# A change to a kernel

A Trainium2 kernel in raw Bass. Each change is traced through the code before it is run; then its result is given, and at the end why.

## The inputs

From the reference program:

~~~python
kernel_name = 'mk_vit_tower_cls_d1_tok_img768_r4_34ed23'
~~~

The reference program's inputs, by name, type and shape:

~~~text
x: float32 [16, 128, 128, 3]
cls_tok: float32 [1, 1, 192]
L0_tok_W: float32 [768, 192]
L0_tok_b: float32 [192]
L0_attn_Wq: float32 [12, 192, 16]
L0_attn_Wk: float32 [12, 192, 16]
L0_attn_Wv: float32 [12, 192, 16]
L0_attn_bq: float32 [12, 16]
L0_attn_bk: float32 [12, 16]
L0_attn_bv: float32 [12, 16]
L0_attn_Wo: float32 [192, 192]
L0_attn_bo: float32 [192]
L0_ffn_slot_params: float32 [192, 8, 4]
L0_ffn_scale: float32 []
L0_ffn_W_down: float32 [8, 192, 24]
L0_ffn_b_down: float32 [8, 24]
L0_ffn_W_up: float32 [8, 24, 192]
L0_ffn_b_up: float32 [8, 192]
~~~

## The kernel

This version passes the check below. Parts that the changes do not touch are left out, as marked.

~~~python
from contextlib import ExitStack
import concourse.bass as bass
from concourse import mybir
F32 = mybir.dt.float32
BF16 = mybir.dt.bfloat16
ALU = mybir.AluOpType
ACT = mybir.ActivationFunctionType
AX = mybir.AxisListType
B, NPATCH, D, PIX = 16, 64, 192, 768
HEADS, HD = 12, 16
TOK = NPATCH + 1
EXPERTS, SLOTS, HID = 8, 4, 24
NS = EXPERTS * SLOTS
PAIRS = B // 2
KC = 2
DC = D // KC
PC = PIX // 128
QW = 32
NG = EXPERTS // 4
RG = DC // 32
HP = HEADS // 2
VW = 2 * HD + 2
SC = 2 * TOK
GROUPS = B // 4
EARLY_IMAGES = B - 4
SM_SCALE = HD ** -0.5
LN_EPS = 1e-5
L2_EPS = 1e-6
MASKED = -1e30
FIELDS_A = [("cls", D), ("btok", D), ("bq", KC), ("bk", KC), ("scale", 1)]
FIELDS_B = [("wq", KC * D), ("wk", KC * D), ("wv", KC * D)]
FIELDS_D = [("bo", D), ("bv", D)]
FIELDS_C = [("wo", KC * D), ("slots", KC * NS), ("wdown", KC * EXPERTS * QW), ("wup", NG * D), ("bdown", NG), ("bup", D)]
def width(fields):
    return sum(n for _, n in fields)
def offsets(fields):
    at, out = 0, {}
    for name, n in fields:
        out[name] = (at, n)
        at += n
    return out
def vit_tower_kernel(nc, xt, wtok, pack_a, pack_b, pack_d, pack_c, out_tok, out_cls):
    with ExitStack() as ctx:
        def sb(name, shape, dt=F32):
            return ctx.enter_context(nc.sbuf_tensor(name, shape, dt))
        def sem(name):
            return ctx.enter_context(nc.semaphore(name))
        ident = sb("ident", [128, 128])
# ... lines 49 to 52 left out
        head_mask = sb("head_mask", [DC, 2])
        block_mask = sb("block_mask", [128, 2, NS])
        expert_mask = sb("expert_mask", [128, 4])
        cls_row_mask = sb("cls_row_mask", [128, GROUPS, B])
        powers = sb("powers", [128, 3])
        halves = sb("halves", [DC, KC, SLOTS])
        var_scale = sb("var_scale", [128, 2])
        var_shift = sb("var_shift", [128, 2])
        wt = sb("wt", [128, PC, D])
        pa = sb("pa", [128, width(FIELDS_A)])
        pb = sb("pb", [DC + 1, width(FIELDS_B)])
        pc = sb("pc", [128, width(FIELDS_C)])
        pd = sb("pd", [128, width(FIELDS_D)])
        def field(name):
            for tile, fields in ((pa, FIELDS_A), (pb, FIELDS_B), (pc, FIELDS_C), (pd, FIELDS_D)):
                if name in offsets(fields):
                    a, n = offsets(fields)[name]
                    return tile[:, a:a + n]
        cls_in, b_tok, b_o, b_v = field("cls"), field("btok"), field("bo"), field("bv")
        b_q, b_k, slot_scale = field("bq"), field("bk"), field("scale")
        w_q = field("wq").rearrange("p (k n) -> p k n", k=KC)
        w_k = field("wk").rearrange("p (k n) -> p k n", k=KC)
        w_v = field("wv").rearrange("p (k n) -> p k n", k=KC)
        w_o = field("wo")[0:DC].rearrange("p (k n) -> p k n", k=KC)
        slots_in = field("slots")[0:DC].rearrange("p (k n) -> p k n", k=KC)
        w_down = field("wdown")[0:DC].rearrange("p (k e h) -> p k e h", k=KC, e=EXPERTS)
        w_up = field("wup").rearrange("p (g n) -> p g n", g=NG)
        b_down, b_up = field("bdown"), field("bup")
        slot_sq = sb("slot_sq", [DC, KC, NS])
        slot_ss = sb("slot_ss", [DC, KC, SLOTS])
        slot_inv = sb("slot_inv", [DC, KC, SLOTS])
        slot_dirs = sb("slot_dirs", [DC, KC, 2, NS])
        xt_first = sb("xt_first", [128, PC, 128])
        xt_next = sb("xt_next", [128, PC, 128])
# ... lines 87 to 129 left out
        cls_ln_t = sb("cls_ln_t", [DC + 1, KC, 128])
# ... lines 131 to 147 left out
        idle = sb("idle", [128, 2 * 128], BF16)
        table = sb("table", [128, 4])
        s_ps = ctx.enter_context(nc.psum_tensor("s_ps", [128, RG, 512], F32))
        q_ps, k_ps, t_ps, o_ps, w_ps = (
            ctx.enter_context(nc.psum_tensor(n, [128, 512], F32)) for n in ("q_ps", "k_ps", "t_ps", "o_ps", "w_ps"))
        hid_ps = s_ps[:, 0, :]
        ys_bank = [s_ps[:, 1, :], s_ps[:, 2, :], s_ps[:, 1, :], s_ps[:, 2, :]]
        y_bank = [t_ps, k_ps, q_ps]
        yc_ps = o_ps
        in_next, in_a, in_b, in_c, in_d = (sem(n) for n in ("in_next", "in_a", "in_b", "in_c", "in_d"))
        in_first, in_wt = [sem("in_first_0"), sem("in_first_1")], [sem("in_wt_0"), sem("in_wt_1")]
        const_a, idle_ready, ones_ready, zeros_ready = (
            sem(n) for n in ("const_a", "idle_ready", "ones_ready", "zeros_ready"))
        head_mask_ready, bias_turned, bias_rows, slot_step, slot_inv_ready = (
            sem(n) for n in ("head_mask_ready", "bias_turned", "bias_rows", "slot_step", "slot_inv_ready"))
        cls_step, cls_key_ready, cls_attn_ready, cls_col_ready, cc_step = (
            sem(n) for n in ("cls_step", "cls_key_ready", "cls_attn_ready", "cls_col_ready", "cc_step"))
        (tok_done, ln1t_done, q_done, k_done, v_done, s_done, pt_done, pv_done, ot_done, wo_done, xnt_done,
         ll_done, dc_done, xx_done) = (sem(n) for n in (
             "tok_done", "ln1t_done", "q_done", "k_done", "v_done", "s_done", "pt_done", "pv_done", "ot_done",
             "wo_done", "xnt_done", "ll_done", "dc_done", "xx_done"))
        (h_ready, ln1_step, ln1_ready, hbo_ready, ln1t_ready, q_ready, k_ready, v_ready, smax_ready, ssub_ready,
         probs_ready, pt_ready, psum_ready, pinv_ready, ctx_ready, ctxt_ready, h1_ready, ln2_step, xn_ready,
         xrel_ready, xnt_ready, cmax_ready, dmax_ready, cexp_ready, dexp_ready, cinv_ready, dinv_ready, comb_ready,
         disp_ready, combt_ready, dispt_ready, slots_ready) = (sem(n) for n in (
             "h_ready", "ln1_step", "ln1_ready", "hbo_ready", "ln1t_ready", "q_ready", "k_ready", "v_ready",
             "smax_ready", "ssub_ready", "probs_ready", "pt_ready", "psum_ready", "pinv_ready", "ctx_ready",
# ... lines 175 to 181 left out
        SLOT_STEPS = 6
        WAIT_INPUTS, WAIT_COPY, WAIT_SOFTMAX, WAIT_NORM2 = 15, 4, 8, 8
        IDENT, POWERS, GROUP_MASK, CAUSAL, BLOCKS, SLOT_MASK, EXPERT_MASK, CONSTANTS = 2, 5, 8, 12, 15, 18, 21, 26
# ... lines 185 to 187 left out
        CLS = {name: i + 1 for i, name in enumerate(names)}
        names = "logits max exp inv comb turned rows".split()
        CC = {name: i + 1 for i, name in enumerate(names)}
        def has(eng, s, n):
            if n > 0:
                eng.wait_ge(s, n)
        def rows_of(k):
            return slice(0, DC + k)
        PC_PARTS = [slice(0, PC // 2), slice(PC // 2, PC)]
        block = ctx.enter_context(nc.Block())
        @block.sync
        def _(sp):
            for i, part in enumerate(PC_PARTS):
                sp.dma_start(wt[:, part, :], wtok[:, part, :]).then_inc(in_wt[i], 16)
            sp.dma_start(xt_next[:, :, :], xt[1]).then_inc(in_next, 16)
            sp.dma_start(pb[0:DC, :], pack_b).then_inc(in_b, 16)
            sp.dma_start(pd[:, :], pack_d).then_inc(in_d, 16)
            sp.dma_start(pc[:, :], pack_c).then_inc(in_c, 16)
            for p in range(2, PAIRS):
                sp.wait_ge(tok_done, p)
                sp.dma_start(xt_next[:, :, :], xt[p]).then_inc(in_next, 16)
            for first, end in ((0, 3), (3, PAIRS - 2), (PAIRS - 1, PAIRS)):
                sp.wait_ge(y_ready, end)
                sp.dma_start(out_tok[:, first:end, :], h_all[:, first:end, :]).then_inc(out_sp, 16)
            sp.wait_ge(yc_ready, 1)
            sp.dma_start(out_cls, cls_out[:, :]).then_inc(out_sp, 16)
            sp.wait_ge(out_sp, 16 * 4)
        @block.gpsimd
        def _(pool):
            made = [0]
            def then(instruction):
                made[0] += 1
                instruction.then_inc(const_a, 1)
                pool.wait_ge(const_a, made[0])
            def keep(tile, compare, fill, base, pattern, channel):
                then(pool.affine_select(out=tile, in_=tile, compare_op=compare, fill=fill, base=base,
                                        pattern=pattern, channel_multiplier=channel))
# ... lines 225 to 248 left out
            def late_masks():
                then(pool.memset(expert_mask[:, :], 1.0))
                keep(expert_mask[:, :], ALU.is_ge, 0.0, 0, [[-QW, 4]], 1)
                keep(expert_mask[:, :], ALU.is_ge, 0.0, QW - 1, [[QW, 4]], -1)
                assert made[0] == EXPERT_MASK
                then(pool.memset(cls_row_mask[:, :, :], 1.0))
                for b in range(4):
                    keep(cls_row_mask[NS * b:NS * b + NS], ALU.is_equal, 0.0, -b, [[-4, GROUPS], [1, B]], 0)
                assert made[0] == CONSTANTS
            def power(dst, src, exponents, step, n):
                pool.wait_ge(step, n)
                pool.tensor_tensor(dst, src, exponents, ALU.pow).then_inc(step, 1)
            def norm1_power(p):
                power(ln1_rstd[:, 1:2], ln1_rstd[:, 0:1], powers[:, 0:1], ln1_step, LN1_STEPS * p + 3)
            def residual(p):
                pool.wait_ge(ln1_ready, p + 1)
                if p == 0:
                    pool.wait_ge(cls_step, CLS["attn"])
                pool.tensor_tensor(h_all[:, p, :], h_all[:, p, :], cls_attn[:, :], ALU.add).then_inc(hbo_ready, 1)
            def norm2_powers(p):
                power(ln2_s[:, 2:4], ln2_s[:, 0:2], powers[:, 1:3], ln2_step, LN2_STEPS * p + 3)
            def relative(p):
                pool.wait_ge(xn_ready, p + 1)
                has(pool, xx_done, p - 1)
                if p == 0:
                    pool.wait_ge(cls_step, CLS["xn"])
                pool.tensor_tensor(xn_rel[p % 2][:, :], xn[:, :], cls_xn[:, :], ALU.subtract).then_inc(xrel_ready, 1)
# ... lines 276 to 292 left out
        def _(pe):
            mm, tr = pe.matmul, pe.transpose
            def two_transposes(dst, src):
                for kc in range(KC):
                    last = tr(dst[0:DC, kc * 128:(kc + 1) * 128], src[:, kc * DC:(kc + 1) * DC], ident[:, :])
                return last
            def two_chunks(dst, lhs, rhs, first=True):
                for kc in range(KC):
                    last = mm(dst, lhs(kc), rhs(kc), start=first and kc == 0, stop=kc == KC - 1)
                return last
            def keep_clock(n, bank):
                for _ in range(n):
                    mm(bank[:, 0:2 * 128], idle[:, 0:128], idle[:, :], start=True, stop=True)
            def turn_biases():
                pe.wait_ge(in_a, 16)
                for i, bias in enumerate((b_q, b_k)):
                    for m in range(KC):
                        at = i * D + m * DC
                        last = tr(w_ps[0:1, at:at + DC], bias[0:DC, m:m + 1], ident[0:DC, 0:DC])
                last.then_inc(bias_turned, 1)
            def cls_turned(src, step):
                pe.wait_ge(cls_step, CLS[step] - 1)
                two_transposes(w_ps, src).then_inc(cls_step, 1)
            def cls_key():
                pe.wait_ge(cls_step, CLS["ln_t"])
                for m in range(KC):
                    last = two_chunks(w_ps[0:DC, m * 128:m * 128 + 32],
                                      lambda k: w_k[rows_of(k), k, m * DC:(m + 1) * DC],
                                      lambda k: cls_ln_t[rows_of(k), k, 0:32])
                last.then_inc(cls_step, 1)
            def cls_value():
                pe.wait_ge(cls_step, CLS["key"])
                two_chunks(w_ps[:, 0:D], lambda k: cls_ln_t[0:DC, k, :], lambda k: w_v[0:DC, k, :]).then_inc(cls_step, 1)
            def cls_projection():
                pe.wait_ge(in_c, 16)
                pe.wait_ge(cls_step, CLS["v_t"])
                two_chunks(w_ps[:, 0:D], lambda k: cls_v_t[:, k, :], lambda k: w_o[:, k, :]).then_inc(cls_step, 1)
            def cls_logits():
                pe.wait_ge(cls_step, CLS["xn_t"])
                pe.wait_ge(slot_step, SLOT_STEPS)
                two_chunks(w_ps[0:64, 0:NS], lambda k: cls_xn_t[:, k, 0:64], lambda k: slot_dirs[:, k, 0, :])\
                    .then_inc(cc_step, 1)
            def turn_cls_weights():
                pe.wait_ge(cc_step, CC["comb"])
                tr(w_ps[:, 0:64], cc[:, :, :].rearrange("p b s -> p (b s)"), ident[0:64, 0:64]).then_inc(cc_step, 1)
            def queries_and_keys(p):
                pe.wait_ge(ln1t_ready, p + 1)
                has(pe, q_ready, p)
                has(pe, dexp_ready, p - 2)
                for m in range(KC):
                    last = two_chunks(q_ps[0:DC, m * 128:(m + 1) * 128],
                                      lambda k: w_q[rows_of(k), k, m * DC:(m + 1) * DC],
                                      lambda k: ln1_t[p % 2][rows_of(k), k, :])
                last.then_inc(q_done, 1)
                has(pe, v_ready, p)
                for m in range(KC):
                    last = two_chunks(k_ps[0:DC, m * 128:(m + 1) * 128],
                                      lambda k: w_k[rows_of(k), k, m * DC:(m + 1) * DC],
                                      lambda k: ln1_t[p % 2][rows_of(k), k, :])
                last.then_inc(k_done, 1)
            def embedding(p, bank, first=False):
                if not first:
                    pe.wait_ge(in_next, 16 * p)
                if p == 2:
                    pe.wait_ge(ln1t_ready, 1)
                if p > 2:
                    pe.wait_ge(ln1t_ready, p)
                x = xt_first if first else xt_next
                for c in range(PC):
                    for i, part in enumerate(PC_PARTS):
                        if first and c == part.start:
                            pe.wait_ge(in_wt[i], 16)
                            pe.wait_ge(in_first[i], 16)
                    last = mm(bank[:, 0:D], x[:, c, :], wt[:, c, :], start=c == 0, stop=c == PC - 1)
                last.then_inc(tok_done, 1)
            def turn_norm1(p, bank):
                pe.wait_ge(ln1_ready, p + 1)
                two_transposes(bank, ln1).then_inc(ln1t_done, 1)
            def values(p):
                pe.wait_ge(k_ready, p + 1)
                for b in range(2):
                    for k in range(KC):
                        for e in range(2):
                            heads = w_v[0:DC, k, :].rearrange("p (i e d) -> p e i d", e=2, d=HD)[:, e]
                            last = mm(k_ps[64 * e:64 * e + 64, b * DC:(b + 1) * DC], ln1_t[p % 2][0:DC, k, 64 * b:64 * b + 64],
                                      heads, start=k == 0, stop=k == KC - 1, skip_group_check=True)
                last.then_inc(v_done, 1)
            def masks(p):
                if p == 0:
                    pe.wait_ge(const_a, CAUSAL)
                has(pe, ssub_ready, 2 * p)
                has(pe, pt_ready, 2 * p)
                for r in range(RG):
                    for b in range(2):
                        mm(s_ps[64 * b:64 * b + 64, r, 0:2 * SC], ident_b[:, 64 * b:64 * b + 64],
                           causal[:, :, :].rearrange("p m j -> p (m j)"), start=True, stop=False,
                           skip_group_check=True)
# ... lines 390 to 402 left out
            def turn_probs(p):
                for g, groups in enumerate((range(0, 1), range(1, RG))):
                    pe.wait_ge(probs_ready, 2 * p + g + 1)
                    for r in groups:
                        for m in range(KC):
                            at = (r - groups.start) * 2 + m
                            last = tr(s_ps[:, g, at * 128:(at + 1) * 128], probs[:, r, m, 1:1 + 128], ident[:, :])
                    last.then_inc(pt_done, 1)
            def context(p, bank):
                pe.wait_ge(pt_ready, 2 * p + 2)
                pe.wait_ge(v_ready, p + 1)
# ... lines 414 to 422 left out
                last.then_inc(pv_done, 1)
            def turn_context(p, bank):
                pe.wait_ge(ctx_ready, p + 1)
                two_transposes(bank, ctx_n).then_inc(ot_done, 1)
            def projection(p, bank):
                pe.wait_ge(ctxt_ready, p + 1)
                two_chunks(bank[:, 0:D], lambda k: ctx_t[:, k, :], lambda k: w_o[:, k, :]).then_inc(wo_done, 1)
            def turn_norm2(p, bank):
                pe.wait_ge(xn_ready, p + 1)
                two_transposes(bank, xn).then_inc(xnt_done, 1)
            def logits_by_token(p):
                pe.wait_ge(xnt_ready, p + 1)
                pe.wait_ge(q_ready, min(p + 3, PAIRS))
                has(pe, dexp_ready, p)
                if p == 0:
                    pe.wait_ge(cls_step, CLS["xn_t"])
                    pe.wait_ge(const_a, SLOT_MASK)
                    pe.wait_ge(slot_step, SLOT_STEPS)
                two_chunks(q_ps[:, 0:NS], lambda k: xn_t[:, k, 0:128], lambda k: slot_dirs[:, k, 0, :])
            def logits_by_slot(p):
                mm(q_ps[0:64, 64:64 + 129], ident_b[:, 0:64], slot_mask[:, :], start=True, stop=False)
                two_chunks(q_ps[0:64, 64:64 + 129],
                           lambda k: slot_dirs[:, k, :, :].rearrange("p b s -> p (b s)"),
                           lambda k: xn_t[:, k, :], first=False).then_inc(ll_done, 1)
            def turn_weights(p):
                pe.wait_ge(comb_ready, p + 1)
                pe.wait_ge(disp_ready, p + 1)
                has(pe, slots_ready, p)
                if p == 0:
                    pe.wait_ge(cc_step, CC["rows"])
                tr(w_ps[:, 0:128], disp[:, :], ident[:, :])
                tr(w_ps[:, 128:256], comb[:, :, :, :].rearrange("p c b s -> p (c b s)"), ident[:, :]).then_inc(dc_done, 1)
            def slot_inputs(p):
                pe.wait_ge(dispt_ready, p + 1)
                pe.wait_ge(combt_ready, p + 1)
                pe.wait_ge(xrel_ready, p + 1)
                for kc in range(KC):
                    last = mm(w_ps[0:DC, kc * 64:(kc + 1) * 64], xn_rel[p % 2][:, kc * DC:(kc + 1) * DC], disp_t[:, :],
                              start=True, stop=True)
                last.then_inc(xx_done, 1)
# ... lines 463 to 486 left out
            def hidden_units(images):
                for n in range(EXPERTS):
                    g, j = divmod(n, 4)
                    at = g * 64 + images.start * SLOTS
                    last = two_chunks(hid_ps[32 * j:32 * j + 32, at:at + len(images) * SLOTS],
                                      lambda k: w_down[:, k, n, :],
                                      lambda k: slots_t[:, k, images.start:images.stop, n * SLOTS:(n + 1) * SLOTS])
                last.then_inc(hid_done, 1)
            def slot_outputs(c):
                has(pe, ys_ready, c - 1)
                for g in range(NG):
                    pe.wait_ge(hid_ready, (NG if c == GROUPS - 1 else 0) + g + 1)
                    last = mm(ys_bank[c][:, 0:D],
                              hidden[:, g, 4 * c:4 * c + 4, :, :].rearrange("p b e s -> p (b e s)"),
                              w_up[:, g, :], start=g == 0, stop=g == NG - 1)
                last.then_inc(ys_done, 1)
            def token_outputs(p):
                pe.wait_ge(combt_ready, p + 1)
                pe.wait_ge(ys_ready, p // 2 + 1)
                has(pe, y_ready, p + 1 - len(y_bank))
                half = slice(64 * (p % 2), 64 * (p % 2) + 64)
                mm(y_bank[p % 3][:, 0:D], comb_t[half, p, :], y_slots[half, p // 2, :], start=True, stop=True)\
                    .then_inc(y_done, 1)
            def cls_outputs(c):
                pe.wait_ge(ys_ready, c + 1)
                last = mm(yc_ps[0:B, 0:D], cls_comb_t[:, c, :], y_slots[:, c, :], start=c == 0, stop=c == GROUPS - 1)
                if c == GROUPS - 1:
                    last.then_inc(yc_done, 1)
            pe.wait_ge(idle_ready, 1)
            keep_clock(WAIT_INPUTS, k_ps)
            embedding(0, t_ps, True)
            embedding(1, o_ps)
            pe.wait_ge(const_a, IDENT)
            turn_biases()
            turn_norm1(0, t_ps)
            keep_clock(WAIT_COPY, q_ps)
            pe.wait_ge(bias_rows, 1)
            cls_turned(cls_ln, "ln_turned")
            pe.wait_ge(in_b, 16)
            pe.wait_ge(ones_ready, 1)
            queries_and_keys(0)
            cls_key()
            turn_norm1(1, o_ps)
            cls_value()
            values(0)
            masks(0)
            scores(0)
            queries_and_keys(1)
            cls_turned(cls_vb, "v_turned")
# ... lines 536 to 596 left out
            token_outputs(PAIRS - 2)
            token_outputs(PAIRS - 1)
            cls_outputs(GROUPS - 1)
        @block.vector
        def _(dve):
            dve.memset(table[:, :], 0.0)
            dve.memset(idle[:, :], 0.0).then_inc(idle_ready, 1)
            dve.memset(ln1_t[0][DC:DC + 1, 1, :], 1.0)
            dve.memset(ln1_t[1][DC:DC + 1, 1, :], 1.0)
            dve.memset(cls_ln_t[DC:DC + 1, 1, :], 1.0).then_inc(ones_ready, 1)
            dve.memset(var_scale[:, 0:1], 1.0)
            dve.memset(var_scale[:, 1:2], float(D))
            dve.memset(var_shift[:, 0:1], LN_EPS)
            dve.memset(var_shift[:, 1:2], 0.0)
            dve.memset(v_pairs[:, :, :, :], 0.0)
            dve.memset(disp[:, :], 0.0)
            dve.memset(comb[:, :, :, :], 0.0)
            dve.memset(hidden[:, :, :, :, :], 0.0).then_inc(zeros_ready, 1)
            dve.wait_ge(zeros_ready, 1)
            dve.memset(v_pairs[0:64, :, :, 2 * HD:2 * HD + 1], 1.0)
            dve.memset(v_pairs[64:128, :, :, 2 * HD + 1:VW], 1.0)
            def cls_statistics():
                dve.bn_stats(c_bn[:, :], cls_in).then_inc(cls_step, 1)
                dve.wait_ge(cls_step, CLS["stats"])
                dve.bn_aggr(c_mv[:, :], c_bn[:, :]).then_inc(cls_step, 1)
                dve.wait_ge(cls_step, CLS["mean"])
                dve.tensor_scalar(c_rstd[:, 0:1], c_mv[:, 1:2], LN_EPS, None, ALU.add).then_inc(cls_step, 1)
            def cls_norm():
                dve.wait_ge(cls_step, CLS["rstd"])
                dve.tensor_scalar(cls_ln[:, :], cls_in, c_mv[:, 0:1], c_rstd[:, 1:2], ALU.subtract, ALU.mult)\
                   .then_inc(cls_step, 1)
            def cls_values():
                dve.wait_ge(cls_step, CLS["v_ps"])
                dve.tensor_copy(cls_v[:, :], w_ps[:, 0:D]).then_inc(cls_step, 1)
                dve.wait_ge(in_d, 16)
                dve.wait_ge(cls_step, CLS["v"])
                dve.tensor_tensor(cls_vb[:, :], cls_v[:, :], b_v, ALU.add).then_inc(cls_step, 1)
            def norm2_mean(bn, mv, src, step, base):
                dve.bn_stats(bn[:, :], src).then_inc(step, 1)
                dve.wait_ge(step, base + 1)
                dve.bn_aggr(mv[:, :], bn[:, :]).then_inc(step, 1)
            def norm2_variance(mv, s, step, base):
                dve.wait_ge(step, base + 2)
                dve.scalar_tensor_tensor(s[:, 0:2], var_scale[:, :], mv[:, 1:2], var_shift[:, :], ALU.mult, ALU.add)\
                   .then_inc(step, 1)
            def norm2_factor(s, step, base):
                dve.wait_ge(step, base + 4)
                dve.tensor_scalar(s[:, 4:5], s[:, 2:3], L2_EPS, s[:, 3:4], ALU.mult, ALU.add).then_inc(step, 1)
                dve.wait_ge(step, base + 5)
                dve.reciprocal(s[:, 5:6], s[:, 4:5]).then_inc(step, 1)
            def cls_output():
                dve.wait_ge(cls_step, CLS["wo_ps"])
                dve.tensor_tensor(cls_attn[:, :], w_ps[:, 0:D], b_o, ALU.add).then_inc(cls_step, 1)
                dve.wait_ge(cls_step, CLS["attn"])
                dve.tensor_tensor(cls_h[:, :], cls_attn[:, :], cls_in, ALU.add).then_inc(cls_step, 1)
                dve.wait_ge(cls_step, CLS["h"])
                norm2_mean(c2_bn, c2_mv, cls_h[:, :], cls_step, CLS["h"])
                norm2_variance(c2_mv, c2_s, cls_step, CLS["h"])
            def cls_norm2():
                norm2_factor(c2_s, cls_step, CLS["h"])
                dve.wait_ge(cls_step, CLS["h"] + LN2_STEPS)
                dve.tensor_scalar(cls_xn[:, :], cls_h[:, :], c2_mv[:, 0:1], c2_s[:, 5:6], ALU.subtract, ALU.mult)\
                   .then_inc(cls_step, 1)
            def cls_largest_logit():
                dve.wait_ge(cc_step, CC["logits"])
                dve.tensor_reduce(cc_max[:, :], w_ps[0:64, 0:NS], AX.X, ALU.max, negate=True).then_inc(cc_step, 1)
            def cls_weights():
                dve.wait_ge(cc_step, CC["exp"])
                dve.reciprocal(cc_inv[:, :], cc_sum[:, :]).then_inc(cc_step, 1)
                dve.wait_ge(cc_step, CC["inv"])
                dve.tensor_scalar(cc[:, :, :], cc_exp[:, :].unsqueeze(1).to_broadcast([64, 4, NS]), cc_inv[:, 0:1], None,
                                  ALU.mult).then_inc(cc_step, 1)
            def cls_rows():
                dve.wait_ge(cc_step, CC["turned"])
                dve.wait_ge(const_a, CONSTANTS)
                dve.tensor_scalar(cls_comb_t[:, :, :], cls_row_mask[:, :, :], w_ps[:, 0:1], None, ALU.mult)\
                   .then_inc(cc_step, 1)
            def parity_mask():
                dve.wait_ge(const_a, GROUP_MASK)
                dve.tensor_reduce(head_mask[:, :], group_mask[:, :, :], AX.X, ALU.add).then_inc(head_mask_ready, 1)
            def slot_squares():
                dve.wait_ge(in_c, 16)
                dve.tensor_tensor(slot_sq[:, :, :], slots_in, slots_in, ALU.mult).then_inc(slot_step, 1)
                dve.wait_ge(slot_step, 1)
                dve.tensor_reduce(slot_ss[:, :, :], slot_sq[:, :, :].rearrange("d k (n s) -> d k s n", s=SLOTS),
                                  AX.X, ALU.add).then_inc(slot_step, 1)
            def slot_directions():
                dve.wait_ge(slot_step, 3)
                dve.tensor_scalar(slot_ss[:, :, :], slot_ss[:, :, :], L2_EPS, None, ALU.add).then_inc(slot_step, 1)
                dve.wait_ge(slot_step, 4)
                dve.reciprocal(slot_inv[:, :, :], slot_ss[:, :, :]).then_inc(slot_step, 1)
                dve.wait_ge(slot_step, 5)
                dve.tensor_scalar(slot_inv[:, :, :], slot_inv[:, :, :], slot_scale[0:DC], None, ALU.mult)\
                   .then_inc(slot_inv_ready, 1)
                dve.wait_ge(slot_inv_ready, 1)
                for k in range(KC):
                    for b in range(2):
                        last = dve.tensor_tensor(
                            slot_dirs[:, k, b, :].rearrange("d (n s) -> d n s", s=SLOTS),
                            slots_in[:, k, :].rearrange("d (n s) -> d n s", s=SLOTS),
                            slot_inv[:, k, :].unsqueeze(1).to_broadcast([DC, EXPERTS, SLOTS]), ALU.mult)
                last.then_inc(slot_step, 1)
            def scores_of(r):
                return s_ps[:, r, 0:2 * SC].rearrange("p r (h j) -> p r h j", j=TOK)
            def largest_scores(p):
                dve.wait_ge(s_done, p + 1)
                dve.tensor_reduce(s_max[:, :, :], scores_of(slice(0, RG)), AX.X, ALU.max).then_inc(smax_ready, 1)
            def subtract_largest(p, g):
                r = slice(0, 1) if g == 0 else slice(1, RG)
                dve.wait_ge(smax_ready, p + 1)
                has(dve, probs_ready, 2 * p - 1 + g)
                dve.tensor_tensor(s_sub[:, r], scores_of(r),
                                  s_max[:, r].unsqueeze(3).to_broadcast([128, r.stop - r.start, 4, TOK]), ALU.subtract)\
                   .then_inc(ssub_ready, 1)
            def residual_and_mean(p, bank):
                dve.wait_ge(wo_done, p + 1)
                dve.wait_ge(hbo_ready, p + 1)
                dve.tensor_tensor(h_all[:, p, :], bank[:, 0:D], h_all[:, p, :], ALU.add).then_inc(h1_ready, 1)
                dve.wait_ge(h1_ready, p + 1)
                norm2_mean(ln2_bn, ln2_mv, h_all[:, p, :], ln2_step, LN2_STEPS * p)
            def variance(p):
                norm2_variance(ln2_mv, ln2_s, ln2_step, LN2_STEPS * p)
            def norm2(p):
                norm2_factor(ln2_s, ln2_step, LN2_STEPS * p)
                dve.wait_ge(ln2_step, LN2_STEPS * (p + 1))
                has(dve, xnt_done, p)
                has(dve, xrel_ready, p)
                dve.tensor_scalar(xn[:, :], h_all[:, p, :], ln2_mv[:, 0:1], ln2_s[:, 5:6], ALU.subtract, ALU.mult)\
                   .then_inc(xn_ready, 1)
            def norm1_statistics(p, bank):
                dve.wait_ge(tok_done, p + 1)
                dve.tensor_tensor(h_all[:, p, :], bank[:, 0:D], b_tok, ALU.add).then_inc(h_ready, 1)
                dve.wait_ge(h_ready, p + 1)
                dve.bn_stats(ln1_bn[:, :], h_all[:, p, :]).then_inc(ln1_step, 1)
                dve.wait_ge(ln1_step, LN1_STEPS * p + 1)
                dve.bn_aggr(ln1_mv[:, :], ln1_bn[:, :]).then_inc(ln1_step, 1)
                dve.wait_ge(ln1_step, LN1_STEPS * p + 2)
                dve.tensor_scalar(ln1_rstd[:, 0:1], ln1_mv[:, 1:2], LN_EPS, None, ALU.add).then_inc(ln1_step, 1)
            def norm1(p):
                dve.wait_ge(ln1_step, LN1_STEPS * (p + 1))
                has(dve, ln1t_done, p)
                dve.tensor_scalar(ln1[:, :], h_all[:, p, :], ln1_mv[:, 0:1], ln1_rstd[:, 1:2],
                                  ALU.subtract, ALU.mult).then_inc(ln1_ready, 1)
            def largest_logits(p):
                dve.wait_ge(ll_done, p + 1)
                has(dve, dexp_ready, p)
                dve.tensor_reduce(c_max[:, :], q_ps[:, 0:NS], AX.X, ALU.max, negate=True).then_inc(cmax_ready, 1)
                dve.tensor_reduce(d_max[:, :], q_ps[0:64, 64:64 + 129], AX.X, ALU.max, negate=True)\
                   .then_inc(dmax_ready, 1)
            def spread_values(p):
                dve.wait_ge(v_done, p + 1)
                has(dve, pv_done, p)
                for e in range(2):
                    rows = slice(64 * e, 64 * e + 64)
                    own = cls_v[rows, :].rearrange("p (i e d) -> p e i d", e=2, d=HD)[:, e]
                    last = dve.tensor_tensor(v_pairs[rows, :, :, HD * e:HD * e + HD],
                                             k_ps[rows, 0:D].rearrange("p (b i d) -> p b i d", b=2, d=HD),
                                             own.unsqueeze(1).to_broadcast([64, 2, HP, HD]), ALU.subtract)
                last.then_inc(v_ready, 1)
            def normalise_context(p, bank):
                dve.wait_ge(pv_done, p + 1)
                o = bank[:, 0:HP * VW].rearrange("p (i w) -> p i w", w=VW)
# ... lines 759 to 765 left out
                dve.tensor_tensor(
                    ctx_n[:, :].rearrange("p (i e d) -> p i e d", e=2, d=HD),
                    o[:, :, 0:2 * HD].rearrange("p i (e d) -> p i e d", e=2),
                    p_inv[:, :].rearrange("p (i e) -> p i e", e=2).unsqueeze(3).to_broadcast([128, HP, 2, HD]),
                    ALU.mult).then_inc(ctx_ready, 1)
            def routing_weights(p):
                dve.wait_ge(cexp_ready, p + 1)
# ... lines 773 to 779 left out
                dve.scalar_tensor_tensor(comb[:, p % 2], c_exp[:, :].unsqueeze(1).to_broadcast([128, 2, NS]), c_inv[:, 0:1],
                                         block_mask[:, :, :], ALU.mult, ALU.mult).then_inc(comb_ready, 1)
                dve.wait_ge(dinv_ready, p + 1)
                dve.tensor_scalar(disp[0:64, :], d_exp[:, 0:128], d_inv[:, 0:1], None, ALU.mult).then_inc(disp_ready, 1)
            def slot(t):
                largest_scores(t)
# ... lines 786 to 802 left out
            def spread_hidden(images):
                for g in range(NG):
                    dve.wait_ge(hact_ready, (NG if images.start else 0) + g + 1)
                    shape = [128, len(images), 4, SLOTS]
                    dve.tensor_tensor(hidden[:, g, images.start:images.stop, 4 * g:4 * g + 4, :],
                                      hid_act[:, g, images.start:images.stop, :].unsqueeze(2).to_broadcast(shape),
                                      expert_mask[:, :].unsqueeze(1).unsqueeze(3).to_broadcast(shape), ALU.mult)\
                       .then_inc(hid_ready, 1)
            def slot_biases(c):
                dve.wait_ge(ys_done, c + 1)
                dve.tensor_tensor(y_slots[:, c, :], ys_bank[c][:, 0:D], b_up, ALU.add).then_inc(ys_ready, 1)
            def token_residual(p):
                dve.wait_ge(y_done, p + 1)
                dve.tensor_tensor(h_all[:, p, :], y_bank[p % 3][:, 0:D], h_all[:, p, :], ALU.add).then_inc(y_ready, 1)
            parity_mask()
            dve.wait_ge(in_a, 16)
            norm1_statistics(0, t_ps)
            cls_statistics()
            norm1(0)
            cls_norm()
            norm1_statistics(1, o_ps)
            norm1(1)
            slot_squares()
            cls_values()
            spread_values(0)
# ... lines 828 to 874 left out
            for p in range(2, EARLY_IMAGES // 2):
                token_residual(p)
            slot_biases(GROUPS - 1)
            for p in range(EARLY_IMAGES // 2, PAIRS):
                token_residual(p)
            dve.wait_ge(yc_done, 1)
            dve.tensor_tensor(cls_out[:, :], yc_ps[0:B, 0:D], cls_h[0:B, :], ALU.add).then_inc(yc_ready, 1)
        @block.scalar
        def _(act):
            for i, part in enumerate(PC_PARTS):
                act.dma_start(xt_first[:, part, :], xt[0, :, part, :]).then_inc(in_first[i], 16)
            act.dma_start(pa[:, :], pack_a).then_inc(in_a, 16)
            def load_table(function, into):
                act.wait_ge(idle_ready, 1)
                act.activation(table[:, into:into + 1], table[:, 0:1], function)
            def chunks_of(ps):
                return ps[0:DC, 0:256].rearrange("p (k r) -> p k r", k=KC)
            def bias_copies():
                act.wait_ge(bias_turned, 1)
                act.activation(w_q[DC:DC + 1, 1, :], w_ps[0:1, 0:D], ACT.Copy)
                act.activation(w_k[DC:DC + 1, 1, :], w_ps[0:1, D:2 * D], ACT.Copy).then_inc(bias_rows, 1)
            def cls_turned(dst, step):
                act.wait_ge(cls_step, CLS[step] - 1)
                act.activation(dst[0:DC], chunks_of(w_ps), ACT.Copy).then_inc(cls_step, 1)
            def cls_key():
                act.wait_ge(cls_step, CLS["key_ps"])
                act.wait_ge(head_mask_ready, 1)
                for e in range(2):
                    last = act.activation(k_heads[:, :, :, e * (SC - 1)], chunks_of(w_ps)[:, :, 0:2], ACT.Copy,
                                          scale=head_mask[:, e:e + 1])
                last.then_inc(cls_step, 1)
            def turned_norm1(p, bank):
                act.wait_ge(ln1t_done, p + 1)
                has(act, v_done, p - 1)
                act.activation(ln1_t[p % 2][0:DC], chunks_of(bank), ACT.Copy).then_inc(ln1t_ready, 1)
            def queries(p):
                act.wait_ge(q_done, p + 1)
                has(act, s_done, p)
                act.activation(q_t[:, :, :], chunks_of(q_ps), ACT.Copy).then_inc(q_ready, 1)
            def keys(p):
                act.wait_ge(k_done, p + 1)
                has(act, s_done, p)
                if p == 0:
                    act.wait_ge(head_mask_ready, 1)
                for e in range(2):
                    last = act.activation(k_heads[:, :, :, 1 + 64 * e:1 + 64 * e + 64],
                                          k_ps[0:DC, 0:256].rearrange("d (m b j) -> d m b j", m=KC, b=2), ACT.Copy,
                                          scale=head_mask[:, e:e + 1])
                last.then_inc(k_ready, 1)
            def exponentials(p, g):
                r = slice(0, 1) if g == 0 else slice(1, RG)
                act.wait_ge(ssub_ready, 2 * p + g + 1)
                has(act, pt_done, 2 * p - 1 + g)
                has(act, psum_ready, p)
                act.activation(probs[:, r].rearrange("p r m j -> p (r m j)"),
                               s_sub[:, r].rearrange("p r h j -> p (r h j)"), ACT.Exp, scale=SM_SCALE)\
                   .then_inc(probs_ready, 1)
            def turned_probs(p):
                for g, pairs in enumerate((slice(0, 2), slice(2, HP))):
                    act.wait_ge(pt_done, 2 * p + g + 1)
                    has(act, pv_done, p)
                    n = 128 * (pairs.stop - pairs.start)
                    act.activation(probs_t[:, pairs, :].rearrange("p i q -> p (i q)"), s_ps[:, g, 0:n], ACT.Copy)\
                       .then_inc(pt_ready, 1)
            def turned_context(p, bank):
                act.wait_ge(ot_done, p + 1)
                has(act, wo_done, p)
                act.activation(ctx_t[:, :, :], chunks_of(bank), ACT.Copy).then_inc(ctxt_ready, 1)
            def turned_norm2(p, bank):
                act.wait_ge(xnt_done, p + 1)
                has(act, ll_done, p)
                act.activation(xn_t[:, :, 0:128], chunks_of(bank), ACT.Copy).then_inc(xnt_ready, 1)
            def routing(p):
                act.wait_ge(cmax_ready, p + 1)
                act.wait_ge(dmax_ready, p + 1)
                has(act, comb_ready, p)
                act.activation(c_exp[:, :], q_ps[:, 0:NS], ACT.Exp, bias=c_max[:, 0:1], accum_out=c_sum[:, 0:1])\
                   .then_inc(cexp_ready, 1)
                has(act, disp_ready, p)
                act.activation(d_exp[:, :], q_ps[0:64, 64:64 + 129], ACT.Exp, bias=d_max[:, 0:1],
                               accum_out=d_sum[:, 0:1]).then_inc(dexp_ready, 1)
            def turned_weights(p):
                act.wait_ge(dc_done, p + 1)
                has(act, xx_done, p)
                act.activation(disp_t[:, :], w_ps[:, 0:64], ACT.Copy).then_inc(dispt_ready, 1)
                rows = slice(64 * (p % 2), 64 * (p % 2) + 64)
                act.activation(comb_t[rows, p, :], w_ps[rows, 128:256], ACT.Copy).then_inc(combt_ready, 1)
            def slot_inputs(p):
                act.wait_ge(xx_done, p + 1)
                for kc in range(KC):
                    last = act.activation(slots_t[:, kc, 2 * p:2 * p + 2, :].rearrange("d b s -> d (b s)"),
                                          w_ps[0:DC, kc * 64:(kc + 1) * 64], ACT.Identity, bias=cls_xn_t[:, kc, 0:1])
                last.then_inc(slots_ready, 1)
            def cls_exponentials():
                act.wait_ge(cc_step, CC["max"])
                act.activation(cc_exp[:, :], w_ps[0:64, 0:NS], ACT.Exp, bias=cc_max[:, 0:1], accum_out=cc_sum[:, 0:1])\
                   .then_inc(cc_step, 1)
            def cls_turned_norm2():
                act.wait_ge(cls_step, CLS["xn_turned"])
                act.activation(cls_xn_t[:, :, :], chunks_of(w_ps), ACT.Copy)
                act.activation(xn_t[:, :, 128:129], chunks_of(w_ps)[:, :, 0:1], ACT.Copy).then_inc(cls_step, 1)
            def slot(t):
                queries(t + 1)
# ... lines 978 to 991 left out
                if t >= 2:
                    slot_inputs(t - 2)
            def hidden_units(images):
                for g in range(NG):
                    at = g * 64 + images.start * SLOTS
                    act.activation(hid_act[:, g, images.start:images.stop, :].rearrange("p b s -> p (b s)"),
                                   hid_ps[:, at:at + len(images) * SLOTS], ACT.Gelu, bias=b_down[:, g:g + 1])\
                       .then_inc(hact_ready, 1)
            load_table(ACT.Exp, 1)
            bias_copies()
            turned_norm1(0, t_ps)
            cls_turned(cls_ln_t, "ln_t")
            queries(0)
            keys(0)
            cls_key()
            turned_norm1(1, o_ps)
            queries(1)
            exponentials(0, 0)
            keys(1)
# ... lines 1011 to 1049 left out
            act.wait_ge(out_act, 16)
def _packed(np, fields, arrays, rows):
    got = np.zeros((rows, width(fields)), np.float32)
    at = 0
    for name, n in fields:
        a = arrays[name]
        got[:a.shape[0], at:at + n] = a.reshape(a.shape[0], n)
        at += n
    return got
def kernel(**inputs):
# ... lines 1060 to 1066 left out
    wt = a["tok_W"].reshape(PC, 128, D).transpose(1, 0, 2)
    def rows(v, n=128):
        return np.broadcast_to(v.reshape(1, -1), (n, v.size))
    def chunks(w):
        return w.reshape(KC, DC, -1).transpose(1, 0, 2)
    def heads(w):
        return chunks(w.transpose(1, 0, 2).reshape(D, D))
# ... lines 1074 to 1080 left out
    pack_a = _packed(np, FIELDS_A, {
        "cls": rows(a["cls_tok"]), "btok": rows(a["tok_b"]),
        "bq": a["attn_bq"].reshape(KC, DC).T, "bk": a["attn_bk"].reshape(KC, DC).T,
        "scale": rows(a["ffn_scale"])}, 128)
    pack_d = _packed(np, FIELDS_D, {"bo": rows(a["attn_bo"]), "bv": rows(a["attn_bv"])}, 128)
# ... lines 1086 to 1092 left out
    for name, v in (("xt", x), ("wtok", wt), ("pack_a", pack_a), ("pack_b", pack_b), ("pack_d", pack_d), ("pack_c", pack_c)):
        arrays[name] = np.ascontiguousarray(v)
        args.append(nc.dram_tensor(name, arrays[name].shape, F32, kind="ExternalInput").ap())
    args.append(nc.dram_tensor("out_tok", (128, PAIRS, D), F32, kind="ExternalOutput").ap())
    args.append(nc.dram_tensor("out_cls", (B, D), F32, kind="ExternalOutput").ap())
# ... lines 1098 to 1104 left out
~~~

## The check

Each version is built for the chip and then run in the instruction-level simulator with its race detector on. The run must end, and the outputs must be finite and agree with the reference within bounds. A version can fail by a data race, a semaphore race, a deadlock, NaN or inf, wrong values, a read of memory that it has not written, or a refusal by the build. The simulator fills memory that was never written with NaN and refuses most reads of bytes that still belong to an earlier tile.

## Change 1, to the kernel above

~~~diff
--- before.py
+++ after.py
@@ -59,17 +59,18 @@
         var_scale = sb("var_scale", [128, 2])
         var_shift = sb("var_shift", [128, 2])
         wt = sb("wt", [128, PC, D])
-        pa = sb("pa", [128, width(FIELDS_A)])
+        rows_in = sb("rows_in", [1, 4 * D])
+        rows = sb("rows", [128, 4 * D])
+        ones = sb("ones", [1, 128])
+        slot_scale = sb("slot_scale", [DC, 1])
         pb = sb("pb", [DC + 1, width(FIELDS_B)])
         pc = sb("pc", [128, width(FIELDS_C)])
-        pd = sb("pd", [128, width(FIELDS_D)])
         def field(name):
-            for tile, fields in ((pa, FIELDS_A), (pb, FIELDS_B), (pc, FIELDS_C), (pd, FIELDS_D)):
+            for tile, fields in ((pb, FIELDS_B), (pc, FIELDS_C)):
                 if name in offsets(fields):
                     a, n = offsets(fields)[name]
                     return tile[:, a:a + n]
-        cls_in, b_tok, b_o, b_v = field("cls"), field("btok"), field("bo"), field("bv")
-        b_q, b_k, slot_scale = field("bq"), field("bk"), field("scale")
+        cls_in, b_tok, b_o, b_v = (rows[:, i * D:(i + 1) * D] for i in range(4))
         w_q = field("wq").rearrange("p (k n) -> p k n", k=KC)
         w_k = field("wk").rearrange("p (k n) -> p k n", k=KC)
         w_v = field("wv").rearrange("p (k n) -> p k n", k=KC)
@@ -154,12 +155,14 @@
         ys_bank = [s_ps[:, 1, :], s_ps[:, 2, :], s_ps[:, 1, :], s_ps[:, 2, :]]
         y_bank = [t_ps, k_ps, q_ps]
         yc_ps = o_ps
-        in_next, in_a, in_b, in_c, in_d = (sem(n) for n in ("in_next", "in_a", "in_b", "in_c", "in_d"))
+        in_next, in_a, in_b, in_c, in_d, in_bias = (
+            sem(n) for n in ("in_next", "in_a", "in_b", "in_c", "in_d", "in_bias"))
+        in_second = [sem("in_second_0"), sem("in_second_1")]
         in_first, in_wt = [sem("in_first_0"), sem("in_first_1")], [sem("in_wt_0"), sem("in_wt_1")]
         const_a, idle_ready, ones_ready, zeros_ready = (
             sem(n) for n in ("const_a", "idle_ready", "ones_ready", "zeros_ready"))
-        head_mask_ready, bias_turned, bias_rows, slot_step, slot_inv_ready = (
-            sem(n) for n in ("head_mask_ready", "bias_turned", "bias_rows", "slot_step", "slot_inv_ready"))
+        head_mask_ready, rows_spread, rows_ready, slot_step, slot_inv_ready = (
+            sem(n) for n in ("head_mask_ready", "rows_spread", "rows_ready", "slot_step", "slot_inv_ready"))
         cls_step, cls_key_ready, cls_attn_ready, cls_col_ready, cc_step = (
             sem(n) for n in ("cls_step", "cls_key_ready", "cls_attn_ready", "cls_col_ready", "cc_step"))
         (tok_done, ln1t_done, q_done, k_done, v_done, s_done, pt_done, pv_done, ot_done, wo_done, xnt_done,
@@ -199,9 +202,9 @@
         def _(sp):
             for i, part in enumerate(PC_PARTS):
                 sp.dma_start(wt[:, part, :], wtok[:, part, :]).then_inc(in_wt[i], 16)
-            sp.dma_start(xt_next[:, :, :], xt[1]).then_inc(in_next, 16)
+            for i, part in enumerate(PC_PARTS):
+                sp.dma_start(xt_next[:, part, :], xt[1, :, part, :]).then_inc(in_second[i], 16)
             sp.dma_start(pb[0:DC, :], pack_b).then_inc(in_b, 16)
-            sp.dma_start(pd[:, :], pack_d).then_inc(in_d, 16)
             sp.dma_start(pc[:, :], pack_c).then_inc(in_c, 16)
             for p in range(2, PAIRS):
                 sp.wait_ge(tok_done, p)
@@ -303,13 +306,11 @@
             def keep_clock(n, bank):
                 for _ in range(n):
                     mm(bank[:, 0:2 * 128], idle[:, 0:128], idle[:, :], start=True, stop=True)
-            def turn_biases():
-                pe.wait_ge(in_a, 16)
-                for i, bias in enumerate((b_q, b_k)):
-                    for m in range(KC):
-                        at = i * D + m * DC
-                        last = tr(w_ps[0:1, at:at + DC], bias[0:DC, m:m + 1], ident[0:DC, 0:DC])
-                last.then_inc(bias_turned, 1)
+            def spread_rows(i, bank):
+                pe.wait_ge(ones_ready, 1)
+                pe.wait_ge((in_a, in_d)[i], 16)
+                mm(bank[:, 0:2 * D], ones[:, :], rows_in[:, i * 2 * D:(i + 1) * 2 * D], start=True, stop=True)\
+                    .then_inc(rows_spread, 1)
             def cls_turned(src, step):
                 pe.wait_ge(cls_step, CLS[step] - 1)
                 two_transposes(w_ps, src).then_inc(cls_step, 1)
@@ -351,8 +352,8 @@
                                       lambda k: ln1_t[p % 2][rows_of(k), k, :])
                 last.then_inc(k_done, 1)
             def embedding(p, bank, first=False):
-                if not first:
-                    pe.wait_ge(in_next, 16 * p)
+                if p >= 2:
+                    pe.wait_ge(in_next, 16 * (p - 1))
                 if p == 2:
                     pe.wait_ge(ln1t_ready, 1)
                 if p > 2:
@@ -360,9 +361,11 @@
                 x = xt_first if first else xt_next
                 for c in range(PC):
                     for i, part in enumerate(PC_PARTS):
-                        if first and c == part.start:
+                        if p == 0 and c == part.start:
                             pe.wait_ge(in_wt[i], 16)
                             pe.wait_ge(in_first[i], 16)
+                        if p == 1 and c == part.start:
+                            pe.wait_ge(in_second[i], 16)
                     last = mm(bank[:, 0:D], x[:, c, :], wt[:, c, :], start=c == 0, stop=c == PC - 1)
                 last.then_inc(tok_done, 1)
             def turn_norm1(p, bank):
@@ -514,16 +517,18 @@
                     last.then_inc(yc_done, 1)
             pe.wait_ge(idle_ready, 1)
             keep_clock(WAIT_INPUTS, k_ps)
+            spread_rows(0, w_ps)
+            keep_clock(WAIT_COPY, k_ps)
             embedding(0, t_ps, True)
             embedding(1, o_ps)
+            spread_rows(1, q_ps)
             pe.wait_ge(const_a, IDENT)
-            turn_biases()
             turn_norm1(0, t_ps)
-            keep_clock(WAIT_COPY, q_ps)
-            pe.wait_ge(bias_rows, 1)
+            keep_clock(WAIT_COPY, k_ps)
             cls_turned(cls_ln, "ln_turned")
             pe.wait_ge(in_b, 16)
-            pe.wait_ge(ones_ready, 1)
+            pe.wait_ge(in_bias, 16 * 3)
+            pe.wait_ge(rows_ready, 2)
             queries_and_keys(0)
             cls_key()
             turn_norm1(1, o_ps)
@@ -603,7 +608,8 @@
             dve.memset(idle[:, :], 0.0).then_inc(idle_ready, 1)
             dve.memset(ln1_t[0][DC:DC + 1, 1, :], 1.0)
             dve.memset(ln1_t[1][DC:DC + 1, 1, :], 1.0)
-            dve.memset(cls_ln_t[DC:DC + 1, 1, :], 1.0).then_inc(ones_ready, 1)
+            dve.memset(cls_ln_t[DC:DC + 1, 1, :], 1.0)
+            dve.memset(ones[:, :], 1.0).then_inc(ones_ready, 1)
             dve.memset(var_scale[:, 0:1], 1.0)
             dve.memset(var_scale[:, 1:2], float(D))
             dve.memset(var_shift[:, 0:1], LN_EPS)
@@ -628,7 +634,7 @@
             def cls_values():
                 dve.wait_ge(cls_step, CLS["v_ps"])
                 dve.tensor_copy(cls_v[:, :], w_ps[:, 0:D]).then_inc(cls_step, 1)
-                dve.wait_ge(in_d, 16)
+                dve.wait_ge(rows_ready, 2)
                 dve.wait_ge(cls_step, CLS["v"])
                 dve.tensor_tensor(cls_vb[:, :], cls_v[:, :], b_v, ALU.add).then_inc(cls_step, 1)
             def norm2_mean(bn, mv, src, step, base):
@@ -686,7 +692,8 @@
                 dve.wait_ge(slot_step, 4)
                 dve.reciprocal(slot_inv[:, :, :], slot_ss[:, :, :]).then_inc(slot_step, 1)
                 dve.wait_ge(slot_step, 5)
-                dve.tensor_scalar(slot_inv[:, :, :], slot_inv[:, :, :], slot_scale[0:DC], None, ALU.mult)\
+                dve.wait_ge(in_bias, 16 * 3)
+                dve.tensor_scalar(slot_inv[:, :, :], slot_inv[:, :, :], slot_scale[:, :], None, ALU.mult)\
                    .then_inc(slot_inv_ready, 1)
                 dve.wait_ge(slot_inv_ready, 1)
                 for k in range(KC):
@@ -815,7 +822,9 @@
                 dve.wait_ge(y_done, p + 1)
                 dve.tensor_tensor(h_all[:, p, :], y_bank[p % 3][:, 0:D], h_all[:, p, :], ALU.add).then_inc(y_ready, 1)
             parity_mask()
-            dve.wait_ge(in_a, 16)
+            dve.wait_ge(rows_spread, 1)
+            dve.tensor_copy(rows[:, 0:2 * D], w_ps[:, 0:2 * D]).then_inc(rows_ready, 1)
+            dve.wait_ge(rows_ready, 1)
             norm1_statistics(0, t_ps)
             cls_statistics()
             norm1(0)
@@ -881,18 +890,23 @@
             dve.tensor_tensor(cls_out[:, :], yc_ps[0:B, 0:D], cls_h[0:B, :], ALU.add).then_inc(yc_ready, 1)
         @block.scalar
         def _(act):
+            act.dma_start(rows_in[:, 0:2 * D], pack_a[0:1, 0:2 * D]).then_inc(in_a, 16)
             for i, part in enumerate(PC_PARTS):
                 act.dma_start(xt_first[:, part, :], xt[0, :, part, :]).then_inc(in_first[i], 16)
-            act.dma_start(pa[:, :], pack_a).then_inc(in_a, 16)
+            act.dma_start(rows_in[:, 2 * D:4 * D], pack_d[0:1, :]).then_inc(in_d, 16)
+            for i, w in enumerate((w_q, w_k)):
+                at = 2 * D + i * KC
+                act.dma_start(w[DC:DC + 1, 1, :].rearrange("o (m j) -> o m j", m=KC),
+                              pack_a[0:DC, at:at + KC].rearrange("j (o m) -> o m j", o=1)).then_inc(in_bias, 16)
+            act.dma_start(slot_scale[:, :], pack_a[0:DC, 2 * D + 2 * KC:2 * D + 2 * KC + 1]).then_inc(in_bias, 16)
             def load_table(function, into):
                 act.wait_ge(idle_ready, 1)
                 act.activation(table[:, into:into + 1], table[:, 0:1], function)
             def chunks_of(ps):
                 return ps[0:DC, 0:256].rearrange("p (k r) -> p k r", k=KC)
-            def bias_copies():
-                act.wait_ge(bias_turned, 1)
-                act.activation(w_q[DC:DC + 1, 1, :], w_ps[0:1, 0:D], ACT.Copy)
-                act.activation(w_k[DC:DC + 1, 1, :], w_ps[0:1, D:2 * D], ACT.Copy).then_inc(bias_rows, 1)
+            def attention_rows():
+                act.wait_ge(rows_spread, 2)
+                act.activation(rows[:, 2 * D:4 * D], q_ps[:, 0:2 * D], ACT.Copy).then_inc(rows_ready, 1)
             def cls_turned(dst, step):
                 act.wait_ge(cls_step, CLS[step] - 1)
                 act.activation(dst[0:DC], chunks_of(w_ps), ACT.Copy).then_inc(cls_step, 1)
@@ -998,7 +1012,7 @@
                                    hid_ps[:, at:at + len(images) * SLOTS], ACT.Gelu, bias=b_down[:, g:g + 1])\
                        .then_inc(hact_ready, 1)
             load_table(ACT.Exp, 1)
-            bias_copies()
+            attention_rows()
             turned_norm1(0, t_ps)
             cls_turned(cls_ln_t, "ln_t")
             queries(0)
~~~

### Trace

1. The diff in order.
- Tiles: `pa` and `pd` go. `rows_in` [1, 768], `rows` [128, 768], `ones` [1, 128] and `slot_scale` [96, 1] arrive, and the four row fields become views of `rows`.
- Semaphores: `in_bias` and `in_second[0..1]` are added; `bias_turned` and `bias_rows` become `rows_spread` and `rows_ready`.
- SP: `xt[1]` is loaded in two parts, on `in_second`; the `pd` load goes.
- PE: `turn_biases` becomes `spread_rows`, which writes `w_ps` and later `q_ps`. The waits in `embedding` are renumbered, `keep_clock` uses `k_ps`, and new waits stand before `queries_and_keys(0)`.
- DVE: a memset of `ones`, a copy `w_ps` to `rows[:, 0:384]`, and changed waits in `cls_values` and `slot_directions`.
- ACT: six DMAs instead of three, plus `slot_scale`; `bias_copies` becomes `attention_rows`, which reads `q_ps` and writes `rows[:, 384:768]`.

2. Space. The added bytes per partition are 3072 + 3072 + 512 + 4 = 6660. The removed bytes are 389·4 + 384·4 = 3092. Growth is 3568 bytes; the total cannot be formed from the printed tiles.

3. Is the row data the same under the new views? `pack_a` columns 0:384 hold cls, then btok, and `pack_d` holds bo, then bv. The view order `cls_in, b_tok, b_o, b_v` takes columns 0, 192, 384 and 576. It matches. `rows()` broadcasts the vectors, so row 0 is enough, and the K=1 product with ones copies it to 128 partitions.

4. Operand rules for `spread_rows`. lhsT is [1, 128], rhs is [1, 384], and the output is [128, 384] fp32, 1536 bytes, inside one 2 KiB bank. `start=True` overwrites. The DVE and ACT reads of PSUM are fp32. All of this is legal.

5. Bias DMAs. The destination `w[DC:DC+1, 1, :]` is partition 96, viewed [1, 2, 96]. The source `pack_a[0:96, at:at+2]` is viewed [1, 2, 96] with j stepping one row. `bq` was packed as `reshape(KC, DC).T`, so element (m, j) is bias m·96+j, which is right. `at` is 384 and then 386; the scale is at column 388. The source's last dim is strided, so it lowers to an element per descriptor: 192 of them, far below the 65,535 per engine in the Trainium skill's page on DMA. `pb[0:DC]` from SP ends at partition 95, so the writes do not overlap.

6. `in_bias` receives 16 from each of three DMAs. Both waits ask for 48, the full total, so no partial mix of completions can meet them. PE waits before `w_q` and `w_k` row 96 are read; DVE waits before `slot_scale` is read. This closes.

7. `embedding`. p=0 waits `in_wt` and `in_first`; p=1 waits `in_second[0]` at c=0 and `in_second[1]` at c=3. p=2 waits `in_next` 16, p=7 waits 96; SP issues six loads for p=2..7, each after `tok_done` p. The reload of `xt_next` for p=2 follows `tok_done` 2, hence embedding 1. The counts agree.

8. The removed `ones_ready` wait before `queries_and_keys(0)`: PE waited for it in `spread_rows(0, w_ps)`. The increment now sits on the later `ones` memset, after the `ln1_t` and `cls_ln_t` memsets in a FIFO engine. Covered.

9. Can `w_ps` be overwritten while DVE copies it? The next PE write is `cls_turned(cls_ln, "ln_turned")`, which waits `cls_step` past the DVE norm. DVE issues that norm after the copy, and its queue is strict FIFO. `keep_clock` uses `k_ps`, another bank.

10. Can `q_ps` be overwritten while ACT copies it? The first later write is `queries_and_keys(0)`, behind `pe.wait_ge(rows_ready, 2)`. Only two increments exist, so 2 means both copies are done. `cls_values` also waits for 2 before it reads `b_v`. These two waits close.

11. What may meet the other `rows_ready` wait? DVE runs `dve.tensor_copy(rows[:, 0:2 * D], ...).then_inc(rows_ready, 1)` and then `dve.wait_ge(rows_ready, 1)`. ACT runs `act.wait_ge(rows_spread, 2)` and then its copy with `.then_inc(rows_ready, 1)`. The intended meaning of 1 is "the DVE copy landed", so ACT's increment must be ordered after DVE's.

12. The search for that order. ACT needs `rows_spread` 2. PE gives 1 at `spread_rows(0, w_ps)`, then runs `keep_clock`, `embedding(0)`, `embedding(1)` and `spread_rows(1, q_ps)`. Their waits are `ones_ready`, `in_a`, `in_wt`, `in_first`, `in_second` and `in_d`. `ones_ready` comes from a DVE memset ahead of the copy; the rest are DMAs. None waits on the DVE copy. ACT's earlier instructions wait on `idle_ready` only. So no chain leads from the DVE increment to the ACT increment.

13. The bad schedule by hand. DVE is held in `parity_mask` by `const_a >= GROUP_MASK`, which Pool supplies. PE meanwhile finishes both embeddings, and `rows_spread` reaches 2. ACT copies `q_ps` and sets `rows_ready` to 1. DVE then issues its copy, and the wait for 1 is already met. `norm1_statistics(0)` reads `b_tok` in `rows[:, 192:384]` while the copy may be unfinished. The Trainium skill's Vector engine page says that the DRAIN does not make a same-engine read after write safe, so that wait was needed.

14. In the usual timing PE spends twelve matmuls and several input loads between the two increments, so DVE probably comes first and the values come out right. The two increments remain unordered either way, and the wait for 1 can be met by either of them. `cls_step` and `cc_step` differ: in the printed lines each step waits for the preceding one before it increments.

15. `rows_spread` has one producer, PE, so the waits for 1 and 2 are sound.

16. Deadlock check. ACT halts in `attention_rows` until PE reaches `spread_rows(1)`; PE there needs only DMAs issued before ACT's and SP's first waits and DVE memsets. DVE needs `rows_spread` 1 from PE and `const_a` from Pool. No cycle appears.

17. Weighing. The layout, space growth, bank reuse and input counts hold up. The fault is `dve.wait_ge(rows_ready, 1)` on a semaphore that DVE and ACT both increment without order. It shows on every schedule as an ambiguous wait, while the read of `rows` ahead of its data is only a possible consequence. The forecast is a semaphore race on `rows_ready`. The main uncertainties are the builder's view of the strided bias DMA and whether the detector reports the ensuing unordered access first.

Verdict before the run: it fails with a semaphore race (chance of passing: 8 in 100).

### Result

The version was refused by the build.

~~~text
ValueError: Your last dimension for pack_a ap.ap=[[1, 2], [389, 96]] isn't contiguous! This results in O(n) DMAs for 1 element each. Fix or silence with `dma_start(..., allow_slow_non_contiguous=True)` or `with nc.allow_non_contiguous_dma(reason=...)`, which add [1, 1] padding
  line 1112, in kernel: vit_tower_kernel(nc, *args)
  line 891, in vit_tower_kernel: @block.scalar
  line 899, in _: act.dma_start(w[DC:DC + 1, 1, :].rearrange("o (m j) -> o m j", m=KC),
~~~

## Trying a fix

The message refuses the first bias DMA because the last dimension of `pack_a` steps 389 elements. `FIELDS_A` has width 192 + 192 + 2 + 2 + 1 = 389, and `"j (o m) -> o m j"` puts the row index j last: 96 one-element reads per m, as `[[1, 2], [389, 96]]` shows. Step 5 saw the stride but checked only the descriptor limit. The host must pack each bias as one 192-element row, m·96+j in order. The unit dimension o is absent from the printed pattern, so the one-column `slot_scale` load could likewise end on the row step; two equal columns give it a contiguous run. Behind the refusal stands the race of steps 11 to 13: ACT's `rows_ready` increment must follow DVE's, which a wait in `attention_rows` supplies.

~~~diff
--- before.py
+++ after.py
@@ -28,5 +28,5 @@
 L2_EPS = 1e-6
 MASKED = -1e30
-FIELDS_A = [("cls", D), ("btok", D), ("bq", KC), ("bk", KC), ("scale", 1)]
+FIELDS_A = [("cls", D), ("btok", D), ("bq", D), ("bk", D), ("scale", 2)]
 FIELDS_B = [("wq", KC * D), ("wk", KC * D), ("wv", KC * D)]
 FIELDS_D = [("bo", D), ("bv", D)]
@@ -63,5 +63,5 @@
         rows = sb("rows", [128, 4 * D])
         ones = sb("ones", [1, 128])
-        slot_scale = sb("slot_scale", [DC, 1])
+        slot_scale = sb("slot_scale", [DC, 2])
         pb = sb("pb", [DC + 1, width(FIELDS_B)])
         pc = sb("pc", [128, width(FIELDS_C)])
@@ -694,5 +694,5 @@
                 dve.wait_ge(slot_step, 5)
                 dve.wait_ge(in_bias, 16 * 3)
-                dve.tensor_scalar(slot_inv[:, :, :], slot_inv[:, :, :], slot_scale[:, :], None, ALU.mult)\
+                dve.tensor_scalar(slot_inv[:, :, :], slot_inv[:, :, :], slot_scale[:, 0:1], None, ALU.mult)\
                    .then_inc(slot_inv_ready, 1)
                 dve.wait_ge(slot_inv_ready, 1)
@@ -896,8 +896,7 @@
             act.dma_start(rows_in[:, 2 * D:4 * D], pack_d[0:1, :]).then_inc(in_d, 16)
             for i, w in enumerate((w_q, w_k)):
-                at = 2 * D + i * KC
-                act.dma_start(w[DC:DC + 1, 1, :].rearrange("o (m j) -> o m j", m=KC),
-                              pack_a[0:DC, at:at + KC].rearrange("j (o m) -> o m j", o=1)).then_inc(in_bias, 16)
-            act.dma_start(slot_scale[:, :], pack_a[0:DC, 2 * D + 2 * KC:2 * D + 2 * KC + 1]).then_inc(in_bias, 16)
+                at = 2 * D + i * D
+                act.dma_start(w[DC:DC + 1, 1, :], pack_a[0:1, at:at + D]).then_inc(in_bias, 16)
+            act.dma_start(slot_scale[:, :], pack_a[0:DC, 4 * D:4 * D + 2]).then_inc(in_bias, 16)
             def load_table(function, into):
                 act.wait_ge(idle_ready, 1)
@@ -907,4 +906,5 @@
             def attention_rows():
                 act.wait_ge(rows_spread, 2)
+                act.wait_ge(rows_ready, 1)
                 act.activation(rows[:, 2 * D:4 * D], q_ps[:, 0:2 * D], ACT.Copy).then_inc(rows_ready, 1)
             def cls_turned(dst, step):
@@ -1095,6 +1095,6 @@
     pack_a = _packed(np, FIELDS_A, {
         "cls": rows(a["cls_tok"]), "btok": rows(a["tok_b"]),
-        "bq": a["attn_bq"].reshape(KC, DC).T, "bk": a["attn_bk"].reshape(KC, DC).T,
-        "scale": rows(a["ffn_scale"])}, 128)
+        "bq": a["attn_bq"].reshape(1, D), "bk": a["attn_bk"].reshape(1, D),
+        "scale": rows(np.repeat(a["ffn_scale"], 2))}, 128)
     pack_d = _packed(np, FIELDS_D, {"bo": rows(a["attn_bo"]), "bv": rows(a["attn_bv"])}, 128)
     pack_b = _packed(np, FIELDS_B, {
~~~

Every `pack_a` load now ends on a unit-step run: 192 elements per bias, two for the scale. The three completions still total 48 on `in_bias`. ACT's increment of `rows_ready` follows the one that DVE's wait for 1 counts, and DVE's copy needs only PE's first spread and Pool, so no cycle forms. `slot_scale` grows four bytes per partition. The remaining risk is a left-out line that used the old semaphores or fields. Chance of passing: 84 in 100.

The patched version passed the check.

The pass confirms that the patched bias and scale loads build and give the right values; the version was not run on a chip. It cures the refusal by packing contiguous sources. No run tested the second scale column or the new wait alone. That wait holds ACT's copy behind DVE's, more order than needed, since the copies share no bank or columns. "The host must pack" is too strong: PE transposes served before, and the message offers an opt-in. A second semaphore for ACT's copy would separate the counts without that order.

## Why change 1 failed

The builder's message supplies the rule for a raw Bass kernel like this one: a DMA whose last dimension is not contiguous is refused unless the call, or a `with nc.allow_non_contiguous_dma(...)` around it, opts in. Before the change, `pa` was loaded with whole rows, and `turn_biases` turned the columns on PE.

For the hidden gap, where both increments of `rows_ready` are 1, the increment that the wait for 1 did not count is safe only if ordered after that wait or after the increment it counted. No program comes out of the failing version.

The trace in hindsight. Step 5 went wrong. It assumed that a strided DMA below the descriptor limit is accepted. The rearrange ending in `j` and the absence of any opt-in argument on the call showed the refused form. Step 17 named this DMA as an uncertainty but ranked it below a race that needs a built program. Step 14 counts twelve matmuls between the two increments of `rows_spread`; the four of `keep_clock(WAIT_COPY, k_ps)` also lie there.

Steps 11 to 13 hold: nothing in the failing version orders the two increments of `rows_ready`. The patched version orders them with `act.wait_ge(rows_ready, 1)`. What the detector would have reported without that wait was not run, so step 17's claim that the fault "shows on every schedule" was not shown by any run.

To carry over. When a change to a raw Bass kernel adds a DMA with a rearranged or sliced DRAM source, write out the [step, count] pairs with the unit dimensions left out; if the last dim's step is above 1 and nothing opts in, expect a refusal by the build before counting descriptors, and see whether the host can pack the data contiguously.
